# A change to a kernel

A Trainium2 kernel in raw Bass. Each change is traced through the code before it is run; then its result is given, and at the end why.

## The inputs

From the reference program:

~~~python
kernel_name = 'mk_macaron_d2_jaxref_r8_45e3f5'
~~~

The reference program's inputs, by name, type and shape:

~~~text
L0_attn_x: float32 [1, 1024, 256]
L0_attn_Wq: float32 [256, 256]
L0_attn_bq: float32 [256]
L0_attn_Wk: float32 [256, 256]
L0_attn_bk: float32 [256]
L0_attn_Wv: float32 [256, 256]
L0_attn_bv: float32 [256]
L0_attn_Wo: float32 [256, 256]
L0_attn_bo: float32 [256]
L0_ffn_gate_w: float32 [2, 256]
L0_ffn_w_gate: float32 [2, 1024, 256]
L0_ffn_w_up: float32 [2, 1024, 256]
L0_ffn_w_down: float32 [2, 256, 1024]
L1_attn_in_proj_w: float32 [1344, 256]
L1_attn_conv_w: float32 [768, 1, 4]
L1_attn_conv_b: float32 [768]
L1_attn_dt_bias: float32 [64]
L1_attn_A_log: float32 [64]
L1_attn_D: float32 [64]
L1_attn_norm_w: float32 [512]
L1_attn_out_proj_w: float32 [256, 512]
L1_ffn_rw1: float32 [256, 128]
L1_ffn_rw2: float32 [128, 8]
L1_ffn_w1: float32 [8, 256, 1024]
L1_ffn_b1: float32 [8, 1024]
L1_ffn_w2: float32 [8, 1024, 256]
L1_ffn_b2: float32 [8, 256]
~~~

## The kernel

This version passes the check below. Parts that the changes do not touch are left out, as marked.

~~~python
from contextlib import ExitStack
import concourse.bass as bass
from concourse import mybir
F32 = mybir.dt.float32
F16 = mybir.dt.float16
BF16 = mybir.dt.bfloat16
I32 = mybir.dt.int32
U32 = mybir.dt.uint32
ALU = mybir.AluOpType
ACT = mybir.ActivationFunctionType
AX = mybir.AxisListType
P = 128
T = 1024
D = 256
NT = T // P
KD = D // P
FF = 1024
CF = FF // P
E0, E1 = 2, 8
TOP1, TOP2 = 1, 2
NB0 = T * TOP1 // P + E0 - 1
NB1 = T * TOP2 // P + E1 - 1
BANK = 512
# ... lines 24 to 29 left out
        self.sem, self.base = sem, base
# ... lines 31 to 34 left out
        self.eng, self.sem, self.n = eng, sem, 0
# ... lines 36 to 39 left out
class Region:
    def __init__(self, tensor, size):
        self.tensor, self.size, self.at = tensor, size, 0
    def take(self, shape, dt, parts=P):
        n = 1
        for s in shape:
            n *= s
        width = {F32: 4, I32: 4, U32: 4, F16: 2, BF16: 2}[dt]
        size = (n * width + 31) // 32 * 32
        assert self.at + size <= self.size, ("region is full", self.at + size, self.size)
        ap = self.tensor[0:parts, self.at // 4:(self.at + size) // 4]
        if dt != F32:
            ap = ap.bitcast(dt)
        self.at += size
        ap = ap[:, 0:n]
        if len(shape) > 1:
            names = "abcd"[:len(shape)]
            ap = ap.rearrange(f"p ({' '.join(names)}) -> p {' '.join(names)}", **dict(zip(names, shape)))
        return ap
class Ctx:
# ... lines 60 to 62 left out
    def sem(self, name, total):
        if name not in self.sems:
            self.sems[name], self.counted[name] = self.stack.enter_context(self.nc.semaphore(name)), 0
        self.counted[name] += total
        return Count(self.sems[name], self.counted[name] - total)
    def sb(self, name, shape, dt):
        return self.stack.enter_context(self.nc.sbuf_tensor(name, shape, dt))
def layernorm_stage(c, x_done, x_count, XN):
# ... lines 71 to 74 left out
    s_hi = c.sem("ln_hi", NT)
    s_lo = c.sem("ln_lo", NT)
    X, XTh, XTl = c.X, c.XTh, c.XTl
    stats, mv, veps, sd, rstd = c.ln_stats, c.ln_mv, c.ln_veps, c.ln_sd, c.ln_rstd
    def dve(eng):
        link = c.dve_link
        eng.wait_ge(*x_done(x_count))
        for t in range(NT):
            ins = eng.bn_stats(stats[:, t, :], X[:, t, :])
        link(ins)
        for t in range(NT):
            ins = eng.bn_aggr(mv[:, t, :], stats[:, t, :])
        link(ins)
        eng.tensor_scalar(veps[:, :], mv[:, :, 1], EPS, None, ALU.add).then_inc(s_var.sem, 1)
        eng.wait_ge(*s_sd(1))
        link(eng.reciprocal(rstd[:, :], sd[:, :]))
        for t in range(NT):
            eng.tensor_scalar(XN[:, t, :], X[:, t, :], mv[:, t, 0:1], rstd[:, t:t + 1],
                              ALU.subtract, ALU.mult).then_inc(s_xn.sem, 1)
        for t in range(NT):
            eng.wait_ge(*s_hi(t + 1))
            eng.tensor_tensor(XTl[:, :, t * P:(t + 1) * P], pst(t), XTh[:, :, t * P:(t + 1) * P],
                              ALU.subtract).then_inc(s_lo.sem, 1)
    def pst(t):
        return c.bank(6 + t % 2)[:, 0:D].rearrange("p (k t) -> p k t", k=KD)
    def act(eng):
        eng.wait_ge(*s_var(1))
        eng.activation(sd[:, :], veps[:, :], ACT.Sqrt).then_inc(s_sd.sem, 1)
        for t in range(NT):
            eng.wait_ge(*s_tps(t + 1))
            eng.activation(XTh[:, :, t * P:(t + 1) * P], pst(t), ACT.Copy).then_inc(s_hi.sem, 1)
    def pe(eng):
        for t in range(NT):
            eng.wait_ge(*s_xn(t + 1))
            if t >= 2:
                eng.wait_ge(*s_lo(t - 1))
# ... lines 111 to 113 left out
    return dict(dve=dve, act=act, pe=pe, xn=s_xn, hi=s_hi, lo=s_lo)
def split_weights(c, jobs, stage, hi_engine=None, lo_engine=None, after=None):
    chunks = []
    for src, hi, lo in jobs:
        n = src.shape[1]
        w = min(n, stage.shape[2])
        for a in range(0, n, w):
            chunks.append((src, hi, lo, a, min(w, n - a)))
    n = len(chunks)
    s_in = [c.sem(("alone" if hi_engine is None else "split") + f"_in{i}", 16 * ((n + 1 - i) // 2)) for i in range(2)]
    s_hi = c.sem("split_hi", n)
    s_lo = c.sem("split_lo", n)
    def sync(eng):
        for i, (src, hi, lo, a, w) in enumerate(chunks):
            if i < 2 and after is not None:
                eng.wait_ge(*after)
            if i >= 2:
                eng.wait_ge(*s_lo(i - 1))
            eng.dma_start(stage[0:src.shape[0], i % 2, 0:w], src[:, a:a + w]).then_inc(s_in[i % 2].sem, 16)
    def hi_part(eng):
        for i, (src, hi, lo, a, w) in enumerate(chunks):
            eng.wait_ge(*s_in[i % 2](16 * (i // 2 + 1)))
            p = src.shape[0]
            if hi_engine == "act":
                ins = eng.activation(hi[:, a:a + w], stage[0:p, i % 2, 0:w], ACT.Copy)
            else:
                ins = eng.tensor_copy(hi[:, a:a + w], stage[0:p, i % 2, 0:w])
            ins.then_inc(s_hi.sem, 1)
            if hi_engine == lo_engine:
                lo_step(eng, i)
    def lo_step(eng, i):
        src, hi, lo, a, w = chunks[i]
        eng.wait_ge(*s_hi(i + 1))
        eng.tensor_tensor(lo[:, a:a + w], stage[0:src.shape[0], i % 2, 0:w], hi[:, a:a + w],
                          ALU.subtract).then_inc(s_lo.sem, 1)
# ... lines 149 to 151 left out
    def alone(eng, begin, end):
        if after is not None:
            eng.wait_ge(*after)
        for i in range(begin, end + 2):
            if i >= begin + 2:
                eng.wait_ge(*s_in[i % 2](16 * (i // 2)))
                src, hi, lo, a, w = chunks[i - 2]
                eng.tensor_copy(hi[:, a:a + w], stage[0:src.shape[0], i % 2, 0:w]).then_inc(s_hi.sem, 1)
                lo_step(eng, i - 2)
                eng.wait_ge(*s_lo(i - 1))
            if i < end:
                src, hi, lo, a, w = chunks[i]
                eng.dma_start(stage[0:src.shape[0], i % 2, 0:w], src[:, a:a + w]).then_inc(s_in[i % 2].sem, 16)
    if hi_engine is None:
        return dict(alone=alone, done=s_lo, count=len(chunks))
    progs = {"sync": sync, hi_engine: hi_part}
# ... lines 168 to 174 stand in the diff
    NYG = 4
    lg = region.take([NT, E], F32)
    sm = region.take([NT, 4], F32)
    pr = region.take([NT, E], F32)
    ex = region.take([NT, E], F32)
    cand = region.take([NT, E], F32)
    mk = [region.take([NT, E], F32) for _ in range(TOPK)]
    mk16 = [region.take([NT, E], F16) for _ in range(TOPK)]
    wk = region.take([TOPK, NT], F32)
    wkh = region.take([TOPK, NT], F32)
    slotf = region.take([TOPK, NT], F32)
    sloti = region.take([TOPK, NT], U32)
# ... lines 187 to 196 left out
    h = region.take([2, FF], F32)
# ... lines 198 to 201 left out
    if not gated:
# ... lines 203 to 206 left out
        act_e = region.take([TOPK, E], F32)
        coefT = region.take([T], F32, parts=2 * E)
    n = lambda name, total: c.sem("moe_" + name, total)
    s_hid = n("hid", 0 if gated else T // BANK)
    s_hida = n("hida", 0 if gated else T // BANK)
# ... lines 212 to 218 left out
    s_sc = n("sc", 16 * NT * TOPK)
# ... lines 220 to 222 left out
    s_xl = n("xl", NB if gated else 2 * NB)
    s_h1 = n("h1", NB)
    s_a = n("a", NB if gated else 0)
# ... lines 226 to 232 left out
    s_yg = [n(f"yg{i}", 16 * (NT * TOPK // NYG)) for i in range(NYG)]
    s_add = n("add", NT * TOPK)
    s_xd = n("xd", NT)
    s_cf = n("cf", 0 if gated else 1)
    s_cft = n("cft", 0 if gated else 1)
    s_cfc = n("cfc", 0 if gated else T // BANK)
    s_bt = n("bt", 0 if gated else NT)
    s_bts = n("bts", 0 if gated else NT)
    HALVES = T // BANK
    def pe(eng):
        L["pe"](eng)
        for ready in W["router_ready"]:
            eng.wait_ge(*ready)
        if gated:
            eng.wait_ge(*L["lo"](NT))
            for t in range(NT):
                tok = slice(t * P, (t + 1) * P)
                i = 0
                for k in range(KD):
                    for a, b in ((c.XTh, W["gh"]), (c.XTh, W["gl"]), (c.XTl, W["gh"])):
# ... lines 253 to 256 left out
        else:
            for s in range(HALVES):
                eng.wait_ge(*L["lo"]((s + 1) * NT // HALVES))
                tok = slice(s * BANK, (s + 1) * BANK)
                i = 0
                for k in range(KD):
                    for a, b in ((W["r1h"], c.XTh), (W["r1l"], c.XTh), (W["r1h"], c.XTl)):
# ... lines 264 to 266 left out
            for t in range(NT):
                eng.wait_ge(*s_hida(t // (NT // HALVES) + 1))
                ins = eng.matmul(c.bank(5)[:, t * E:(t + 1) * E], hid[:, t * P:(t + 1) * P], W["r2"],
# ... lines 270 to 272 left out
        for t in range(NT):
            out = c.bank(4)[:, t * E:(t + 1) * E]
            todo = [(c.before16, k, t) for k in range(TOPK)] + [(c.ones16, k, u) for u in range(t) for k in range(TOPK)]
            for i, (m, k, u) in enumerate(todo):
                eng.matmul(out, m[:, :], mk16[k][:, u, :], start=(i == 0), stop=(i == len(todo) - 1))
        for k in range(TOPK):
# ... lines 279 to 282 left out
        if not gated:
# ... lines 284 to 289 left out
            W["bias_pe"](eng)
        eng.wait_ge(*s_eb(1))
        def turn_x(b, p):
            eng.wait_ge(*s_xg[p](16 * (b // 2 + 1) if isinstance(b, int) else b * 8 + 16 - 8 * p))
            if not isinstance(b, int) or b > 0:
                eng.wait_ge(*s_xl(b if gated else 2 * b))
# ... lines 296 to 298 left out
        def first(b, p):
            e = eng.value_load(ebi[0:1, bass.ds(b, 1)], min_val=0, max_val=E - 1)
            eng.wait_ge(*s_xl(b + 1 if gated else 2 * b + 2))
            mats = W["first"]
            for m, (wh, wl, row) in enumerate(mats):
                for s in range(FF // BANK):
                    out = c.bank(2 * m + s) if gated else c.bank(2 * p + s)
                    i, last = 0, 3 * KD - 1 + (row is not None)
                    if row is not None:
                        eng.matmul(out, selb[:, p, :], row[:, s * BANK:(s + 1) * BANK], start=True, stop=False)
                        i = 1
                    for k in range(KD):
                        at = bass.ds(e * (KD * FF) + (k * FF + s * BANK), BANK)
                        for a, w in ((xgh, wh), (xgh, wl), (xgl, wh)):
                            ins = eng.matmul(out, a[:, p, k, :], w[:, at], start=(i == 0), stop=(i == last))
# ... lines 314 to 323 left out
        def second(b, p, first_use=False):
# ... lines 325 to 327 left out
            w2h, w2l = W["second"]
            i = 0
            for q in range(2):
                eng.wait_ge(*s_hl(2 * b + q + 1))
                for j in range(half):
                    at = bass.ds(e * (CF * D) + (q * half + j) * D, D)
                    for a, w in ((hTh, w2h), (hTh, w2l), (hTl, w2h)):
                        ins = eng.matmul(c.bank(6)[:, 0:D], a[:, q * half + j, :], w[:, at],
# ... lines 336 to 338 left out
        for ready in W["block_ready"]:
            eng.wait_ge(*ready)
        def step(b, p, first_use=False, x=True):
# ... lines 342 to 345 left out
            second(b, p, first_use)
# ... lines 347 to 357 left out
        second(NB - 1, 0)
        if not gated:
            for t in range(NT):
                if t >= 2:
                    eng.wait_ge(*s_bts(t - 1))
                eng.matmul(c.bank(t % 2)[:, 0:D], coefT[:, t * P:(t + 1) * P], W["cb"], start=True, stop=True)\
                    .then_inc(s_bt.sem, 1)
    assert NB % 2 == 1
    def act(eng):
        L["act"](eng)
        if not gated:
            for s in range(HALVES):
                eng.wait_ge(*s_hid(s + 1))
                eng.activation(hid[:, s * BANK:(s + 1) * BANK], c.bank(s), ACT.Gelu).then_inc(s_hida.sem, 1)
        eng.wait_ge(*s_d(1))
        eng.activation(ex[:, :, :], lg[:, :, :], ACT.Exp).then_inc(s_ex.sem, 1)
        if not gated:
            eng.wait_ge(*s_cft(1))
# ... lines 376 to 381 stand in the diff
        def block_act(b, p):
            eng.wait_ge(*s_h1(b + 1))
            if gated:
                eng.activation(h[:, p, :], c.banks(0, 2), ACT.Silu).then_inc(s_a.sem, 1)
            else:
                eng.activation(h[:, p, :], c.banks(2 * p, 2), ACT.Gelu).then_inc(s_h.sem, 1)
        def block_h(b, p):
            for q in range(2):
                eng.wait_ge(*s_ht(2 * b + q + 1))
                eng.activation(hTh[:, q * 4:q * 4 + 4, :], c.bank(4 + q).rearrange("p (j t) -> p j t", j=4), ACT.Copy)\
                    .then_inc(s_hh.sem, 1)
        def step(b, p, x=True):
            block_h(b, p)
            block_act(b + 1, 1 - p)
            if x:
                block_x(b + 2, p)
        block_x(0, 0)
        block_x(1, 1)
        block_act(0, 0)
        with eng.Fori(0, NB // 2 - 1) as i:
            step(2 * i, 0)
            step(2 * i + 1, 1)
        step(NB - 3, 0)
        step(NB - 2, 1, x=False)
        block_h(NB - 1, 0)
    def dve(eng):
        L["dve"](eng)
        link = c.dve_link
        full3 = lambda ap: ap.unsqueeze(2).to_broadcast([P, NT, E])
        eng.wait_ge(*s_lg(1))
        lgp = c.bank(5)[:, 0:NE].rearrange("p (t e) -> p t e", e=E)
        link(eng.tensor_reduce(sm[:, :, 0], lgp, AX.X, ALU.max))
        eng.tensor_tensor(lg[:, :, :], lgp, full3(sm[:, :, 0]), ALU.subtract).then_inc(s_d.sem, 1)
        eng.wait_ge(*s_ex(1))
        link(eng.tensor_reduce(sm[:, :, 1], ex[:, :, :], AX.X, ALU.add))
        link(eng.reciprocal(sm[:, :, 2], sm[:, :, 1]))
        link(eng.tensor_tensor(pr[:, :, :], ex[:, :, :], full3(sm[:, :, 2]), ALU.mult))
        for k in range(TOPK):
            link(eng.tensor_reduce(wk[:, k, :], pr[:, :, :], AX.X, ALU.max))
            link(eng.tensor_tensor(tmp[:, :, :], pr[:, :, :], full3(wk[:, k, :]), ALU.is_equal))
            link(eng.scalar_tensor_tensor(cand[:, :, :], tmp[:, :, :], -16.0, c.iota_e[E], ALU.mult, ALU.add))
            link(eng.tensor_reduce(sm[:, :, 3], cand[:, :, :], AX.X, ALU.min))
            link(eng.tensor_tensor(mk[k][:, :, :], cand[:, :, :], full3(sm[:, :, 3]), ALU.is_equal))
            if k + 1 < TOPK:
                link(eng.scalar_tensor_tensor(pr[:, :, :], mk[k][:, :, :], -4.0, pr[:, :, :], ALU.mult, ALU.add))
        for k in range(TOPK):
# ... lines 428 to 432 left out
        if TOPK == 2:
# ... lines 434 to 437 left out
        link(eng.tensor_tensor(cmp8[:, :, :], nblk[:, 3, :].unsqueeze(2).to_broadcast([P, E, NT]),
                               c.step128[:, :].unsqueeze(1).to_broadcast([P, E, NT]), ALU.is_gt))
        link(eng.tensor_reduce(nblk[:, 0, :], cmp8[:, :, :], AX.X, ALU.add))
# ... lines 441 to 443 left out
        link(eng.tensor_tensor(nblk[:, 2, :], nblk[:, 1, :], nblk[:, 0, :], ALU.subtract))
        link(eng.tensor_scalar(nblk[:, 2, :], nblk[:, 2, :], float(P), None, ALU.mult))
        link(eng.tensor_tensor(full[:, :, :], c.bank(4)[:, 0:NE].rearrange("p (t e) -> p t e", e=E),
                               nblk[:, 2, :].unsqueeze(1).to_broadcast([P, NT, E]), ALU.add))
        for k in range(TOPK):
            link(eng.tensor_tensor(tmp[:, :, :], mk[k][:, :, :], full[:, :, :], ALU.mult))
            link(eng.tensor_reduce(slotf[:, k, :], tmp[:, :, :], AX.X, ALU.add))
        eng.tensor_copy(sloti[:, :, :], slotf[:, :, :]).then_inc(s_slot.sem, 1)
        link(eng.tensor_tensor(ebc[:, :, :], c.iota_b[:, 0:NB].unsqueeze(2).to_broadcast([P, NB, E]),
                               nblk[:, 1, :].unsqueeze(1).to_broadcast([P, NB, E]), ALU.is_ge))
        link(eng.tensor_reduce(ebf[:, :], ebc[:, :, :], AX.X, ALU.add))
        eng.tensor_scalar(ebi[:, :], ebf[:, :], float(E - 1), None, ALU.min).then_inc(s_eb.sem, 1)
        if not gated:
            link(eng.tensor_scalar(sel[:, :], ebf[0:2 * E, :], float(E - 1), c.row_expert[0:2 * E, :], ALU.min, ALU.is_equal))
            link(eng.tensor_copy(act_e[:, 0, :], cnt))
            link(eng.tensor_scalar(act_e[:, :, :], act_e[:, :, :], 0.5, None, ALU.is_gt))
            for k in range(TOPK):
                link(eng.tensor_scalar(tmp[:, :, :], mk[k][:, :, :], -1.0, 1.0, ALU.mult, ALU.add))
                link(eng.tensor_tensor(tmp[:, :, :], tmp[:, :, :], act_e[:, k, :].unsqueeze(1).to_broadcast([P, NT, E]), ALU.mult))
                for a, m in ((0, tmp), (E, mk[k])):
                    dst = coef[:, :, a:a + E]
                    if k == 0:
                        link(eng.tensor_tensor(dst, m[:, :, :], full3(wk[:, k, :]), ALU.mult))
                    else:
                        link(eng.tensor_tensor(cand[:, :, :], m[:, :, :], full3(wk[:, k, :]), ALU.mult))
# ... lines 469 to 474 stand in the diff
                eng.tensor_copy(selb[:, p, :], sel[:, bass.ds(b, 1)].to_broadcast([2 * E, P])).then_inc(s_xl.sem, 1)
            eng.tensor_tensor(xgl[:, p, :, :], c.bank(7)[:, 0:D].rearrange("p (k t) -> p k t", k=KD), xgh[:, p, :, :],
                              ALU.subtract).then_inc(s_xl.sem, 1)
        def block_gate(b, p):
            if gated:
                eng.wait_ge(*s_a(b + 1))
                eng.tensor_tensor(h[:, p, :], h[:, p, :], c.banks(2, 2), ALU.mult).then_inc(s_h.sem, 1)
        def block_h(b, p):
            for q in range(2):
                eng.wait_ge(*s_hh(2 * b + q + 1))
                eng.tensor_tensor(hTl[:, q * 4:q * 4 + 4, :], c.bank(4 + q).rearrange("p (j t) -> p j t", j=4),
                                  hTh[:, q * 4:q * 4 + 4, :], ALU.subtract).then_inc(s_hl.sem, 1)
# ... lines 487 to 509 left out
        for t in range(NT):
            for k in range(TOPK):
                g = t * TOPK + k
                eng.wait_ge(*s_yg[g % NYG](16 * (g // NYG + 1)))
                eng.scalar_tensor_tensor(c.X[:, t, :], yg[:, g % NYG, :], wkh[:, k, t:t + 1], c.X[:, t, :],
                                         ALU.mult, ALU.add).then_inc(s_add.sem, 1)
                eng.wait_ge(*s_add(g + 1))
            if not gated:
                eng.wait_ge(*s_bt(t + 1))
                eng.scalar_tensor_tensor(c.X[:, t, :], c.bank(t % 2)[:, 0:D], 0.5, c.X[:, t, :], ALU.mult, ALU.add)\
# ... lines 520 to 522 left out
    def pool(eng):
# ... lines 524 to 526 left out
        for t in range(NT):
            for k in range(TOPK):
                eng.indirect_dma_start(c.xg_dram[0:NB * P, :], bass.IndirectOffsetOnAxis(ap=sloti[:, k, t:t + 1], axis=0),
                                       XN[:, t, :], None).then_inc(s_sc.sem, 16)
        if meanwhile is not None:
            meanwhile(eng)
        for p in range(2):
            eng.wait_ge(*s_ys[p](16 * ((NB + 1 - p) // 2)))
        for t in range(NT):
            for k in range(TOPK):
                g = t * TOPK + k
# ... lines 538 to 541 left out
    def sync(eng):
        eng.wait_ge(*s_sc(16 * NT * TOPK))
        def load(b, p, free=True):
            if free:
                eng.wait_ge(*s_xt(b - 1))
            eng.dma_start(xg[:, p, :], c.xg_dram[bass.ds(b * P, P), :]).then_inc(s_xg[p].sem, 16)
        def store(b, p):
            eng.wait_ge(*s_yo(b + 1))
            eng.dma_start(c.yg_dram[bass.ds(b * P, P), :], yo[:, p, :]).then_inc(s_ys[p].sem, 16)
        load(0, 0, False)
        load(1, 1, False)
        load(2, 0)
        with eng.Fori(0, NB // 2 - 1) as i:
            load(2 * i + 3, 1)
            store(2 * i, 0)
            load(2 * i + 4, 0)
            store(2 * i + 1, 1)
        store(NB - 3, 0)
        store(NB - 2, 1)
        store(NB - 1, 0)
    return dict(pe=pe, act=act, dve=dve, pool=pool, sync=sync, done=s_xd, count=NT)
def l1_weights(c, A, stage, w1_split, w2_stored, w1_h, w1_l, w2_h, w2_l, rr_h, rr_l, rw2, brow, cb, region, after):
    b1l = region.take([FF], F16, parts=E1)
    split = split_weights(c, [(A["b1row"], brow[0:E1, :], b1l)], stage, "pool", "pool")
    n = lambda name, total: c.sem("bias_" + name, total)
    s_in = n("in", 16 * 4)
# ... lines 568 to 579 left out
    def sync(eng):
        for w in after:
            eng.wait_ge(*w)
        eng.dma_start(rw2, A["rw2"]).then_inc(s_in.sem, 16)
        eng.dma_start(gb[:, :, :], A["b1col"].rearrange("p (e c) -> p e c", e=E1)).then_inc(s_in.sem, 16)
        eng.dma_start(b2s, A["b2"]).then_inc(s_in.sem, 16)
        eng.dma_start(cb[E1:2 * E1, :], A["b2"]).then_inc(s_in.sem, 16)
        split["sync"](eng)
        for w in w2_stored:
            eng.wait_ge(*w)
        half = w2_h.shape[1] // 2
        for a in (0, half):
            for dst, src in ((w2_h, "w2h_dram"), (w2_l, "w2l_dram")):
                eng.dma_start(dst[:, a:a + half], A[src][:, a:a + half]).then_inc(s_w2.sem, 16)
        eng.wait_ge(*split["done"](1))
        eng.dma_start(brow[E1:2 * E1, :], b1l).then_inc(s_row.sem, 16)
    def bias_act(eng):
        eng.wait_ge(*s_in(64))
        eng.activation(gb[:, :, :], gb[:, :, :], ACT.Gelu).then_inc(s_g.sem, 1)
    def bias_pe(eng):
# ... lines 600 to 602 left out
        for e in range(E1):
            for j in range(CF):
                at = slice(e * CF * D + j * D, e * CF * D + (j + 1) * D)
                for g, w in ((gz_h, w2_h), (gz_h, w2_l), (gz_l, w2_h)):
                    ins = eng.matmul(c.bank(6)[0:E1, 0:D], g[:, e, j, :], w[:, at], start=(i == 0), stop=(i == last))
# ... lines 608 to 610 left out
    def bias_dve(eng):
# ... lines 612 to 618 left out
        for e in range(E1):
            ins = eng.tensor_tensor(diag(gz_l, e), gb[:, e, :], diag(gz_h, e), ALU.subtract)
# ... lines 621 to 623 left out
    stage_ = dict(sync=sync, pool=split["pool"])
    W = dict(r1h=rr_h, r1l=rr_l, r2=rw2, router_ready=[w1_split["done"](1), s_in(64)], first=[(w1_h, w1_l, brow)], second=(w2_h, w2_l),
             block_ready=[w1_split["done"](w1_split["count"]), s_w2(64), s_row(16)], cb=cb,
             bias_pe=bias_pe, bias_act=bias_act, bias_dve=bias_dve)
    return stage_, W
# ... lines 629 to 634 left out
def attention_weights(c, A, region):
    mats, jobs = {}, []
    for m in ("wq", "wk", "wv", "wo"):
        mats[m] = tuple(region.take([KD * D], F16) for _ in range(2))
        jobs.append((A[m], *mats[m]))
    return {m: tuple(x.rearrange("p (k e) -> p k e", k=KD) for x in v) for m, v in mats.items()}, jobs
def attention_stage(c, x_done, x_count, A, region, mats, mats_ready, stage, stage_free, before_heads):
# ... lines 642 to 652 left out
    at = region.at
    qk = {m: tuple(region.take([KD, T], F16) for _ in range(2)) for m in ("wq", "wk")}
    region.at = at
    pt = region.take([RING, BANK], F32)
    ct = region.take([2, T], F32, parts=VW)
    region.at = max(region.at, at + 4 * KD * T * 2)
# ... lines 659 to 663 left out
    zero = region.take([1], F16)
# ... lines 665 to 671 left out
    L = layernorm_stage(c, x_done, x_count, XN)
# ... lines 673 to 707 left out
    def sync(eng):
        eng.wait_ge(*x_done(x_count))
# ... lines 710 to 713 left out
        for j, (m, order) in enumerate((("wq", (0, 0, 1)), ("wk", (0, 1, 0)))):
            for e in range(KD):
                eng.wait_ge(*s_pl(4 * j + 2 * e + 2))
                for g, part in enumerate(order):
# ... lines 718 to 720 left out
        def load(h, p, first_use=False):
            if not first_use:
                eng.wait_ge(*s_st((h - 1) * NP))
            for m, dst in (("wq", qs), ("wk", ks)):
                src = A[m + "_dram"][:, bass.ds(h * DK, DK), :]
                eng.dma_start(dst[0:QK_ROWS, p, :], src).then_inc(s_ld[p].sem, 16)
# ... lines 727 to 731 left out
        def w2_in(h, p):
            eng.dma_start(stage[:, p, :], A["w2"][:, bass.ds(h * W2_CHUNK, W2_CHUNK)]).then_inc(s_wi[p].sem, 16)
        def w2_out(h, p):
            for dst, src in (("w2h_dram", w2h), ("w2l_dram", w2l)):
                eng.dma_start(A[dst][:, bass.ds(h * W2_CHUNK, W2_CHUNK)], src[:, p, :]).then_inc(s_ws[p].sem, 16)
# ... lines 737 to 752 left out
        for e in range(KD):
            eng.dma_start(num[:, e, :], A["num_dram"][e * P:(e + 1) * P, :]).then_inc(s_bk.sem, 16)
            heads = H0 // KD
            eng.dma_start(den[:, e, :], A["den_dram"][e * heads:(e + 1) * heads, :].unsqueeze(1)
                          .to_broadcast([heads, DK, T])).then_inc(s_bk.sem, 16)
    def pe(eng):
        L["pe"](eng)
        eng.wait_ge(*mats_ready)
        for j, (m, e, s) in enumerate(PROJ):
            tok = slice(s * BANK, (s + 1) * BANK)
            eng.wait_ge(*L["lo"]((s + 1) * NT // 2))
            if j >= 2:
                eng.wait_ge(*s_pl(j - 1))
            wh, wl = mats[m]
# ... lines 767 to 866 left out
    def act(eng):
        L["act"](eng)
        eng.wait_ge(*s_c(64))
        for j, (m, e, s) in enumerate(PROJ):
            eng.wait_ge(*s_pj(j + 1))
            b = 0 if m == "wq" else 1
            eng.activation(qk[m][0][:, e, s * BANK:(s + 1) * BANK], c.bank(j % 2), ACT.Identity, bias=bias[:, b, e:e + 1])\
                .then_inc(s_ph.sem, 1)
        def row(h, p):
            eng.wait_ge(*s_mr(h + 1))
            slot = (p + NT) % 2
            eng.activation(qs[MAX_ROW:MAX_ROW + 1, p, :], c.banks(2 * slot, 2)[MAX_ROW:MAX_ROW + 1, :], ACT.Copy)\
                .then_inc(s_mc.sem, 1)
        def head(h, p, first_use=False, last=False):
            for j, (k, a, w) in enumerate(PIECES):
                eng.wait_ge(*s_st(h * NP + j + 1))
                if not first_use or j >= RING:
                    eng.wait_ge(*s_pv(h * NP + j - RING + 1))
                eng.activation(pt[:, j % RING, 0:w], c.bank(4 + j % 2)[:, 0:w], ACT.Exp, scale=DK ** -0.5).then_inc(s_ex.sem, 1)
            if not last:
                row(h + 1, 1 - p)
        row(0, 0)
        head(0, 0, True)
        head(1, 1)
        with eng.Fori(1, H0 // 2 - 1) as i:
            head(2 * i, 0)
            head(2 * i + 1, 1)
        head(H0 - 2, 0)
        head(H0 - 1, 1, last=True)
        for k in range(KD):
            eng.wait_ge(*s_nm(k + 1))
            eng.activation(c.XTh[:, k, :], num[:, k, :], ACT.Copy).then_inc(s_nh.sem, 1)
    def dve(eng):
# ... lines 900 to 915 left out
        for j, (m, e, s) in enumerate(PROJ):
# ... lines 917 to 919 left out
            eng.scalar_tensor_tensor(qk[m][1][:, e, tok], c.bank(j % 2), bias[:, b, e:e + 1], qk[m][0][:, e, tok],
                                     ALU.add, ALU.subtract).then_inc(s_pl.sem, 1)
# ... lines 922 to 925 left out
        def maxima(h, p):
            for u in range(NT):
                slot = (p + u) % 2
                eng.wait_ge(*s_sm(h * NT + u + 1))
                eng.tensor_reduce(mx[:, p, u:u + 1], c.banks(2 * slot, 2)[:, 0:(u + 1) * P], AX.X, ALU.max).then_inc(s_mx.sem, 1)
# ... lines 931 to 954 left out
        for k in range(KD):
            eng.wait_ge(*s_nh(k + 1))
            eng.tensor_tensor(c.XTl[:, k, :], num[:, k, :], c.XTh[:, k, :], ALU.subtract).then_inc(s_nl.sem, 1)
        for t in range(NT):
            eng.wait_ge(*s_o(t + 1))
            eng.tensor_tensor(c.X[:, t, :], c.bank(t % 2)[:, 0:D], c.X[:, t, :], ALU.add).then_inc(s_oa.sem, 1)
            eng.wait_ge(*s_oa(t + 1))
            eng.tensor_tensor(c.X[:, t, :], c.X[:, t, :], bo[:, :], ALU.add).then_inc(s_xd.sem, 1)
    def pool(eng):
# ... lines 964 to 977 left out
        def split_w2(h, p, first_use=False):
# ... lines 979 to 982 left out
            eng.tensor_tensor(w2h[:, p, :], stage[:, p, :], zero32[:, :].to_broadcast([P, W2_CHUNK]), ALU.add).then_inc(s_wh.sem, 1)
            eng.wait_ge(*s_wh(h + 1))
            eng.tensor_tensor(w2l[:, p, :], stage[:, p, :], w2h[:, p, :], ALU.subtract).then_inc(s_wl.sem, 1)
# ... lines 986 to 994 left out
    return dict(pe=pe, act=act, dve=dve, pool=pool, sync=sync, done=s_xd, count=NT,
                w2_stored=[s_ws[p](16 * H0) for p in range(2)])
# ... lines 997 to 1009 left out
    return dict(w2h_dram=(P, E1 * CF * D, F16), w2l_dram=(P, E1 * CF * D, F16), wq_dram=(3, H0 * DK, T, F16), wk_dram=(3, H0 * DK, T, F16), num_dram=(H0 * DK, T, F32), den_dram=(H0, T, F32))
# ... lines 1011 to 1016 left out
def mixer_stage(c, x_done, x_count, A, region, region2, stage, after):
    n = lambda name, total: c.sem("mix_" + name, total)
    take, take2 = region.take, region2.take
    wo_h, wo_l = (take2([INTER // P * D], F16) for _ in range(2))
    wg_h, wg_l = (take2([KD * (INTER + NH)], F16) for _ in range(2))
    at = region2.at
    wx_h, wx_l = (take2([KD * XC], F16) for _ in range(2))
    end = region2.at
    region2.at = at
# ... lines 1026 to 1028 left out
    region2.at = max(end, region2.at)
    at = region2.at
    XN = take2([NT, D], F32)
    region2.at = at
    v = take2([2, T], F32)
    th = take2([2, T], F32)
    region2.at = at
# ... lines 1036 to 1041 left out
    region2.at = at + 4 * 4 * T
# ... lines 1043 to 1121 left out
    def sync(eng):
        for w in after:
            eng.wait_ge(*w)
        eng.wait_ge(*x_done(x_count))
        for dst, name in ((conv[:, :, :], "mix_conv"), (vec[:, :, :], "mix_vec"), (masks[:, :, :], "mix_masks")):
            eng.dma_start(dst, A[name].rearrange("p (a b) -> p a b", a=dst.shape[1])).then_inc(s_c.sem, 16)
        eng.dma_start(low[:, :], A["mix_low"]).then_inc(s_c.sem, 16)
        split["sync"](eng)
        eng.wait_ge(*s_ed(1))
        eng.wait_ge(*s_bl(3))
        eng.wait_ge(*s_tc(8))
        eng.dma_start(normw[:, :], A["mix_norm"]).then_inc(s_nw.sem, 16)
    three = lambda x, w: ((x[0], w[0]), (x[0], w[1]), (x[1], w[0]))
    def pe(eng):
        L["pe"](eng)
        xT = (c.XTh, c.XTl)
        eng.wait_ge(*split["done"](split["count"]))
# ... lines 1139 to 1148 left out
        for ch in range(NX):
            if ch >= 2:
                eng.wait_ge(*s_cv(ch - 1))
            for q in range(T // BANK):
                eng.wait_ge(*L["lo"]((q + 1) * NT // 2))
# ... lines 1154 to 1228 left out
        def gate(t, first):
# ... lines 1230 to 1237 left out
        def tile(t, p, first=False, last=False):
# ... lines 1239 to 1267 left out
    def act(eng):
# ... lines 1269 to 1277 left out
        def turned(ch):
            for q in range(2):
                eng.wait_ge(*s_tp(2 * ch + q + 1))
                src = c.bank(4 + q).rearrange("p (t n) -> p t n", t=4)
                if ch < 4:
                    eng.activation(xt[:, 4 * q:4 * q + 4, ch * P:(ch + 1) * P], src, ACT.Copy).then_inc(s_tc.sem, 1)
# ... lines 1284 to 1294 left out
        for i, ch in enumerate((4, 5)):
            eng.wait_ge(*s_si(ch + 1))
            eng.activation(tiles(2 * i), v[:, ch % 2, :].rearrange("p (t n) -> p t n", t=NT), ACT.Copy).then_inc(s_bh.sem, 1)
# ... lines 1298 to 1308 left out
        def m_hi(t, u, first):
# ... lines 1310 to 1312 left out
            eng.activation(mh[:, u % 2, :, :].rearrange("p h l -> p (h l)"), lx[:, u % 2, :], ACT.Copy).then_inc(s_mh.sem, 1)
        def state(t, k):
            eng.wait_ge(*s_s(2 * t + k + 1))
            eng.activation(Sh[:, :], S[:, :], ACT.Copy).then_inc(s_sh.sem, 1)
        def y_hi(t):
            eng.wait_ge(*s_yt(t + 1))
            eng.activation(yT[:, 0, :, :], c.bank(7).rearrange("p (k t) -> p k t", t=P), ACT.Copy).then_inc(s_yh.sem, 1)
# ... lines 1320 to 1322 left out
        def x_hi(t, p):
            eng.wait_ge(*s_xf(t + 1))
            eng.activation(xhl[:, p, :, 0:HD], xf.rearrange("p (h d) -> p h d", d=HD), ACT.Copy).then_inc(s_xh.sem, 1)
        def tile(t, p, first=False, last=False):
# ... lines 1327 to 1330 left out
            eng.activation(xddh[:, :], xf, ACT.Copy).then_inc(s_xdh.sem, 1)
# ... lines 1332 to 1356 left out
    def dve(eng):
# ... lines 1358 to 1362 left out
        over_t = lambda i: vec[:, i, :].unsqueeze(1).to_broadcast([P, NT, NH])
# ... lines 1364 to 1396 left out
        for i, ch in enumerate((4, 5)):
# ... lines 1398 to 1400 left out
            eng.tensor_tensor(bc[:, :, 2 * i + 1, :], v[:, ch % 2, :].rearrange("p (t n) -> p t n", t=NT), bc[:, :, 2 * i, :],
                              ALU.subtract).then_inc(s_bl.sem, 1)
        eng.wait_ge(*s_bh(3))
        for q in range(2):
            ins = eng.tensor_tensor(bc[:, 4 * q:4 * q + 4, 5, :], c.bank(4 + q).rearrange("p (t n) -> p t n", t=4),
                                    bc[:, 4 * q:4 * q + 4, 4, :], ALU.subtract)
# ... lines 1407 to 1417 left out
        per_head = lambda ap, t: ap[:, bass.ds(t, 1), :].rearrange("p o h -> p (o h)").unsqueeze(2).to_broadcast([P, NH, HD])
        def dt_x(t, p):
# ... lines 1420 to 1422 left out
            eng.tensor_tensor(xhl[:, p, :, HD:], heads(xf), xhl[:, p, :, 0:HD], ALU.subtract).then_inc(s_xl.sem, 1)
        def decay_x(t, first):
# ... lines 1425 to 1429 left out
            eng.tensor_tensor(xddl[:, :], xf, xddh[:, :], ALU.subtract).then_inc(s_xdl.sem, 1)
        def times_g(t, u):
            eng.wait_ge(*s_lx(t * UNITS + u + 1))
            x = lx[:, u % 2, :].rearrange("p (h l) -> p h l", l=Q)
            eng.tensor_tensor(x, x, gm[:, :].unsqueeze(1).to_broadcast([P, HU, Q]), ALU.mult).then_inc(s_m.sem, 1)
        def m_lo(t, u, first):
            eng.wait_ge(*s_mh(t * UNITS + u + 1))
            eng.tensor_tensor(ml[:, u % 2, :, :].rearrange("p h l -> p (h l)"), lx[:, u % 2, :],
                              mh[:, u % 2, :, :].rearrange("p h l -> p (h l)"), ALU.subtract).then_inc(s_ml.sem, 1)
        def state(t, k):
            tot = etot[:, k, bass.ds(t, 1), :].rearrange("p o h -> p (o h)").unsqueeze(2).to_broadcast([P, NH, HD])
# ... lines 1441 to 1445 left out
            eng.tensor_tensor(Sl[:, :], S[:, :], Sh[:, :], ALU.subtract).then_inc(s_sl.sem, 1)
# ... lines 1447 to 1469 left out
        def output(t):
            eng.wait_ge(*s_yh(t + 1))
            eng.tensor_tensor(yT[:, 1, :, :], c.bank(7).rearrange("p (k t) -> p k t", t=P), yT[:, 0, :, :], ALU.subtract)\
                .then_inc(s_yl.sem, 1)
            eng.wait_ge(*s_o(t + 1))
            x = c.X[:, bass.ds(t, 1), :].rearrange("p o d -> p (o d)")
            eng.tensor_tensor(x, x, c.bank(3)[:, 0:D], ALU.add).then_inc(s_xd.sem, 1)
        def g_masked(t):
            eng.wait_ge(*s_g(t + 1))
            for k in range(2):
                rows = slice(k * Q, (k + 1) * Q)
# ... lines 1481 to 1483 left out
        def tile(t, p, first=False, last=False):
# ... lines 1485 to 1520 left out
    def pool(eng):
# ... lines 1522 to 1530 left out
        def tile(t, p, first=False):
# ... lines 1532 to 1535 left out
            for u in range(UNITS):
                if not (first and u < 2):
                    eng.wait_ge(*s_sg(t * UNITS + u - 1))
                x = a[:, bass.ds(t, 1), u * HU:(u + 1) * HU].rearrange("p o h -> p (o h)").unsqueeze(2).to_broadcast([P, HU, Q])
                eng.tensor_tensor(prod[:, u % 2, :].rearrange("p (h l) -> p h l", l=Q), x,
                                  low[:, :].unsqueeze(1).to_broadcast([P, HU, Q]), ALU.mult).then_inc(s_pr.sem, 1)
                if u == 2 and not first:
                    rstd(t - 1)
                if u == 3:
                    x = xt[:, bass.ds(t, 1), :].rearrange("p o (h d) -> p (o h) d", d=HD)
                    eng.wait_ge(*s_xf(t + 1))
                    eng.tensor_tensor(x, x, vec[:, 2, :].unsqueeze(2).to_broadcast([P, NH, HD]), ALU.mult).then_inc(s_xd2.sem, 1)
# ... lines 1548 to 1553 left out
    return dict(pe=pe, act=act, dve=dve, pool=pool, sync=sync, done=s_xd, count=NT)
def mixer_layouts(v):
# ... lines 1556 to 1562 left out
    return dict(
# ... lines 1564 to 1574 left out
W1_FIRST = 14
def program(nc, A, out, stages="fafmsm"):
    with ExitStack() as stack:
# ... lines 1578 to 1581 left out
        c.X = c.sb("X", [P, NT, D], F32)
# ... lines 1583 to 1587 left out
        iota = c.sb("iota", [P, NT * E0 + NT * E1 + 32 + NT + 1], F32)
        a = NT * E0
        b = a + NT * E1
        c.iota_e = {E0: iota[:, 0:a].rearrange("p (t e) -> p t e", e=E0), E1: iota[:, a:b].rearrange("p (t e) -> p t e", e=E1)}
        c.iota_b = iota[:, b:b + 32]
        c.step128 = iota[:, b + 32:b + 32 + NT]
        c.row_expert = iota[:, b + 32 + NT:b + 33 + NT]
        c.ln_stats = c.sb("ln_stats", [P, NT, 6], F32)
        c.ln_mv = c.sb("ln_mv", [P, NT, 2], F32)
        c.ln_veps = c.sb("ln_veps", [P, NT], F32)
        c.ln_sd = c.sb("ln_sd", [P, NT], F32)
        c.ln_rstd = c.sb("ln_rstd", [P, NT], F32)
        stage = c.sb("stage", [P, 2, 1024], F32)
        small = c.sb("small", [P, 512], F32)
        smallr = Region(small, 2048)
        size0 = 4 * 3 * E0 * KD * FF + 2048 + 672
# ... lines 1604 to 1610 stand in the diff
        s_out = c.sem("stored", 16 * NT)
        s_link = c.sem("dve_link", 0)
        c.zeroed = s_zero(16)
        c.xg_dram = A["xg_dram"]
        c.yg_dram = A["yg_dram"]
        r0 = Region(mem0, size0)
        gate_h, gate_l, up_h, up_l, down_h, down_l = (r0.take([E0 * KD * FF], F16) for _ in range(6))
        rg_h, rg_l = (smallr.take([KD, E0], F16) for _ in range(2))
        r1 = Region(mem1, 4 * E1 * KD * FF)
        w1_h, w1_l = (r1.take([E1 * KD * FF], F16) for _ in range(2))
        r2 = Region(mem2, 4 * E1 * CF * D)
# ... lines 1622 to 1638 stand in the diff
        mixer_at = 0
        n_l0, n_l1 = 0, 0
        l1_ready = False
# ... lines 1642 to 1648 stand in the diff
                    keep = Region(mem0, size0)
                    brow = keep.take([FF], F16, parts=2 * E1)
                    cb = keep.take([D], F32, parts=2 * E1)
                    mixer_at = keep.at
                    weights, W1 = l1_weights(c, A, stage, split1, w2_stored, w1_h, w1_l, w2_h, w2_l, rr_h, rr_l, rw2, brow, cb, keep,
                                             [done(count), split1["done"](split1["count"])])
                    progs.append(weights)
                    l1_at = keep.at
                reg = Region(mem0, size0)
                reg.at = l1_at
                st = moe_stage(c, done, count, E1, TOP2, NB1, False, W1, reg)
                W1 = dict(W1, bias_pe=lambda e: None, bias_act=lambda e: None, bias_dve=lambda e: None)
            elif kind == "a":
                st = attention_stage(c, done, count, A, Region(mem2, mats_at), mats, split0["done"](split0["count"]),
                                     stage, split1["done"](split1["count"]),
                                     lambda eng: split1["alone"](eng, W1_FIRST, split1["count"]))
                w2_stored = st["w2_stored"]
            elif kind == "s":
                reg = Region(mem0, size0)
                reg.at = mixer_at
                half = Region(mem2, 4 * E1 * CF * D)
                half.at = half.size // 2
                st = mixer_stage(c, done, count, A, reg, half, stage, [split1["done"](split1["count"])])
            progs.append(st)
            if kind == "s" and l1_ready:
                s_back = c.sem("w2l_back", 16)
                def back(eng, mixed=st["done"](st["count"])):
                    eng.wait_ge(*mixed)
                    eng.dma_start(w2_l, A["w2l_dram"]).then_inc(s_back.sem, 16)
                progs.append(dict(sync=back))
                W1 = dict(W1, block_ready=W1["block_ready"] + [s_back(16)])
            done, count = st["done"], st["count"]
# ... lines 1681 to 1694 stand in the diff
                for t in range(NT):
                    eng.wait_ge(*done(count - NT + t + 1))
                    eng.dma_start(out[t * P:(t + 1) * P, :], c.X[:, t, :]).then_inc(s_out.sem, 16)
                eng.wait_ge(*s_out(16 * NT))
            @block.scalar
            def _(eng):
                for g in progs:
                    if "act" in g:
# ... lines 1703 to 1721 stand in the diff
            @block.gpsimd
            def _(eng):
                for g in progs:
                    if "pool" in g:
                        g["pool"](eng)
def layouts(v):
    import numpy as np
    f = lambda a: np.ascontiguousarray(a, dtype=np.float32) if a.dtype == np.float32 else np.ascontiguousarray(a)
    v = {k: np.asarray(a) for k, a in v.items()}
    io = np.concatenate([np.tile(np.arange(E0), NT), np.tile(np.arange(E1), NT), np.arange(32), np.arange(NT) * P])
    j = np.arange(P)
    d = dict(
        x=v["L0_attn_x"].reshape(T, D),
        gate=v["L0_ffn_gate_w"].reshape(E0, KD, P).transpose(2, 1, 0).reshape(P, KD * E0),
        w_gate=v["L0_ffn_w_gate"].reshape(E0, FF, KD, P).transpose(3, 0, 2, 1).reshape(P, -1),
        w_up=v["L0_ffn_w_up"].reshape(E0, FF, KD, P).transpose(3, 0, 2, 1).reshape(P, -1),
        w_down=v["L0_ffn_w_down"].reshape(E0, D, CF, P).transpose(3, 0, 2, 1).reshape(P, -1),
        rw1=v["L1_ffn_rw1"].reshape(KD, P, P).transpose(1, 0, 2).reshape(P, -1),
        rw2=v["L1_ffn_rw2"],
        w1=v["L1_ffn_w1"].reshape(E1, KD, P, FF).transpose(2, 0, 1, 3).reshape(P, -1),
# ... lines 1742 to 1746 left out
        before=(j[:, None] < j[None, :]).astype(np.float32),
# ... lines 1748 to 1752 left out
def build(nc, arrays, stages="fafmsm"):
    A = {k: nc.dram_tensor(f"in_{k}", a.shape, mybir.dt.from_np(a.dtype), kind="ExternalInput").ap() for k, a in arrays.items()}
    scratch = dict(xg_dram=(NB1 * P, D, F32), yg_dram=(NB1 * P, D, F32), **attention_scratch())
    for k, (*shape, dt) in scratch.items():
        A[k] = nc.dram_tensor(k, tuple(shape), dt, kind="Internal").ap()
# ... lines 1758 to 1767 left out
~~~

## The check

Each version is built for the chip and then run in the instruction-level simulator with its race detector on. The run must end, and the outputs must be finite and agree with the reference within bounds. A version can fail by a data race, a semaphore race, a deadlock, NaN or inf, wrong values, a read of memory that it has not written, or a refusal by the build. The simulator fills memory that was never written with NaN and refuses most reads of bytes that still belong to an earlier tile.

## Change 1, to the kernel above

~~~diff
--- before.py
+++ after.py
@@ -168,7 +168,30 @@
     if hi_engine != lo_engine:
         progs[lo_engine] = lo_part
     return dict(progs, done=s_lo, count=len(chunks))
-def moe_stage(c, x_done, x_count, E, TOPK, NB, gated, W, region, meanwhile=None):
+def first_weights(c, A, raw, router, router_raw, mats):
+    s_in = [c.sem(f"split_in{i}", 16 * 4) for i in range(len(mats))]
+    s_hi = c.sem("split_hi", 1 + len(mats))
+    s_lo = c.sem("split_lo", 1 + len(mats))
+    size = mats[0][1].shape[1]
+    def sync(eng):
+        for i, (src, hi, lo) in enumerate(mats):
+            for j in range(4):
+                at = slice(j * size // 4, (j + 1) * size // 4)
+                eng.dma_start(raw[:, i, at], src[:, at]).then_inc(s_in[i].sem, 16)
+    def router_dve(eng):
+        eng.tensor_copy(router[0], router_raw).then_inc(s_hi.sem, 1)
+        eng.wait_ge(*s_hi(1))
+        eng.tensor_tensor(router[1], router_raw, router[0], ALU.subtract).then_inc(s_lo.sem, 1)
+    def act(eng):
+        for i, (src, hi, lo) in enumerate(mats):
+            eng.wait_ge(*s_in[i](64))
+            eng.activation(hi, raw[:, i, :], ACT.Copy).then_inc(s_hi.sem, 1)
+    def dve(eng):
+        for i, (src, hi, lo) in enumerate(mats):
+            eng.wait_ge(*s_hi(i + 2))
+            eng.tensor_tensor(lo, raw[:, i, :], hi, ALU.subtract).then_inc(s_lo.sem, 1)
+    return dict(sync=sync, router_dve=router_dve, act=act, dve=dve, done=s_lo, count=1 + len(mats))
+def moe_stage(c, x_done, x_count, E, TOPK, NB, gated, W, region, meanwhile=None, weights_act=None, weights_dve=None):
     XN = region.take([NT, D], F32)
     L = layernorm_stage(c, x_done, x_count, XN)
     NE = NT * E
@@ -376,6 +399,8 @@
             for s in range(HALVES):
                 eng.activation(coefT[:, s * BANK:(s + 1) * BANK], c.bank(s)[0:2 * E, :], ACT.Copy).then_inc(s_cfc.sem, 1)
             W["bias_act"](eng)
+        if weights_act is not None:
+            weights_act(eng)
         def block_x(b, p):
             eng.wait_ge(*s_xt(b + 1))
             eng.activation(xgh[:, p, :, :], c.bank(7)[:, 0:D].rearrange("p (k t) -> p k t", k=KD), ACT.Copy).then_inc(s_xh.sem, 1)
@@ -469,6 +494,8 @@
                         link(eng.tensor_tensor(dst, dst, cand[:, :, :], ALU.add))
             eng.sem_inc(s_cf.sem, 1)
             W["bias_dve"](eng)
+        if weights_dve is not None:
+            weights_dve(eng)
         def block_x(b, p):
             eng.wait_ge(*s_xh(b + 1))
             if not gated:
@@ -1604,7 +1631,8 @@
         mem0 = c.sb("mem0", [P, size0 // 4], F32)
         mem1 = c.sb("mem1", [P, E1 * KD * FF], F32)
         mem2 = c.sb("mem2", [P, E1 * CF * D], F32)
-        s_const = c.sem("const", 48)
+        zero = mem1[:, 3 * E0 * KD * FF:3 * E0 * KD * FF + D]
+        s_const = c.sem("const", 64)
         s_x = c.sem("x_loaded", 16 * NT)
         s_zero = c.sem("xg_zeroed", 16)
         s_z = c.sem("zeros_made", 3)
@@ -1622,17 +1650,20 @@
         w2_h, w2_l = (r2.take([E1 * CF * D], F16) for _ in range(2))
         rr_h, rr_l = (smallr.take([KD, P], F16) for _ in range(2))
         rw2 = smallr.take([E1], F32)
+        router_raw = smallr.take([KD * E0], F32)
         flat = lambda ap: ap.rearrange("p a b -> p (a b)")
         mats_r = Region(mem2, 4 * E1 * CF * D)
         mats_r.at = mats_r.size - 4 * KD * D * 4
         mats_at = mats_r.at
         mats, mat_jobs = attention_weights(c, A, mats_r)
-        split0 = split_weights(c, [(A["gate"], rg_h.rearrange("p a b -> p (a b)"), rg_l.rearrange("p a b -> p (a b)")),
-                                         (A["w_gate"], gate_h, gate_l), (A["w_up"], up_h, up_l),
-                                         (A["w_down"], down_h, down_l), *mat_jobs], stage, "act", "dve")
-        progs = [split0]
-        W0 = dict(gh=rg_h, gl=rg_l, router_ready=[split0["done"](1)], first=[(gate_h, gate_l, None), (up_h, up_l, None)],
-                  second=(down_h, down_l), block_ready=[split0["done"](split0["count"] - 4)])
+        flat2 = lambda ap: ap.rearrange("p a b -> p (a b)")
+        raw = mem1[:, 0:3 * E0 * KD * FF].rearrange("p (i n) -> p i n", i=3)
+        first = first_weights(c, A, raw, (flat2(rg_h), flat2(rg_l)), router_raw,
+                              [(A["w_gate"], gate_h, gate_l), (A["w_up"], up_h, up_l), (A["w_down"], down_h, down_l)])
+        split0 = split_weights(c, mat_jobs, stage, "act", "dve", after=s_z(3))
+        W0 = dict(gh=rg_h, gl=rg_l, router_ready=[first["done"](1)], first=[(gate_h, gate_l, None), (up_h, up_l, None)],
+                  second=(down_h, down_l), block_ready=[first["done"](first["count"])])
+        progs = [dict(sync=lambda eng: (first["sync"](eng), split0["sync"](eng)))]
         split1 = split_weights(c, [(A["rw1"], flat(rr_h), flat(rr_l)), (A["w1"], w1_h, w1_l)], stage,
                                after=split0["done"](split0["count"]))
         done, count = s_x, 16 * NT
@@ -1642,7 +1673,9 @@
         for n, kind in enumerate(stages):
             if kind == "f":
                 st = moe_stage(c, done, count, E0, TOP1, NB0, True, W0, Region(mem2, mats_at),
-                               (lambda eng: split1["alone"](eng, 0, W1_FIRST)) if n == 0 else None)
+                               (lambda eng: split1["alone"](eng, 0, W1_FIRST)) if n == 0 else None,
+                               (lambda eng: (first["act"](eng), split0["act"](eng))) if n == 0 else None,
+                               (lambda eng: (first["dve"](eng), split0["dve"](eng))) if n == 0 else None)
             elif kind == "m":
                 if not l1_ready:
                     l1_ready = True
@@ -1681,14 +1714,15 @@
         with nc.Block() as block:
             @block.sync
             def _(eng):
-                for t in range(NT):
-                    eng.dma_start(c.X[:, t, :], A["x"][t * P:(t + 1) * P, :]).then_inc(s_x.sem, 16)
+                eng.dma_start(router_raw, A["gate"]).then_inc(s_const.sem, 16)
                 eng.dma_start(c.ident[:, :], A["ident"]).then_inc(s_const.sem, 16)
                 eng.dma_start(iota[:, :], A["iota"]).then_inc(s_const.sem, 16)
                 eng.dma_start(stage[:, 0, 0:P], A["before"]).then_inc(s_const.sem, 16)
+                for t in range(NT):
+                    eng.dma_start(c.X[:, t, :], A["x"][t * P:(t + 1) * P, :]).then_inc(s_x.sem, 16)
                 eng.wait_ge(*s_z(3))
-                zero = mem1[:, 0:NB1 * D].rearrange("p (b d) -> p b d", d=D)
-                eng.dma_start(A["xg_dram"].rearrange("(b p) d -> p b d", p=P), zero).then_inc(s_zero.sem, 16)
+                eng.dma_start(A["xg_dram"].rearrange("(b p) d -> p b d", p=P), zero[:, :].unsqueeze(1).to_broadcast([P, NB1, D]))\
+                    .then_inc(s_zero.sem, 16)
                 for g in progs:
                     if "sync" in g:
                         g["sync"](eng)
@@ -1703,19 +1737,20 @@
                         g["act"](eng)
             @block.vector
             def _(eng):
-                eng.memset(mem1[:, 0:NB1 * D], 0.0).then_inc(s_z.sem, 1)
+                eng.memset(zero[:, :], 0.0).then_inc(s_z.sem, 1)
                 eng.memset(c.ones16[:, :], 1.0).then_inc(s_z.sem, 1)
-                eng.wait_ge(*s_const(48))
+                eng.wait_ge(*s_const(64))
                 eng.tensor_copy(c.before16[:, :], stage[:, 0, 0:P]).then_inc(s_z.sem, 1)
                 eng.wait_ge(*s_z(3))
                 c.dve_link = Chain(eng, s_link.sem)
+                first["router_dve"](eng)
                 for g in progs:
                     if "dve" in g:
                         g["dve"](eng)
             @block.tensor
             def _(eng):
                 eng.wait_ge(*s_z(3))
-                eng.wait_ge(*s_const(48))
+                eng.wait_ge(*s_const(64))
                 for g in progs:
                     if "pe" in g:
                         g["pe"](eng)
~~~

### Trace

1. Hunks in order.
- New `first_weights`: semaphores `split_in0..2` (64 each), `split_hi` and `split_lo` (4 each); twelve DMAs into `raw`; splits on ACT and DVE. `moe_stage` gains two callbacks.
- ACT and DVE of `moe_stage`: the callbacks run after routing and before the block loop.
- `program`: `zero` becomes a 256-column slice of `mem1`; `s_const` totals 64.
- `router_raw` is taken from `small`; `raw` lies in `mem1`; `split0` keeps only the four attention matrices, with `after=s_z(3)`; `W0` waits on `first`; `progs` starts with a sync-only entry.
- The first `f` stage receives the callbacks.
- Sync block: gate is loaded early, X after the constants, and the zero fill reads a broadcast source.
- Vector and tensor blocks: smaller memset, waits of 64, `router_dve`.

2. Shapes and space. E0*KD*FF = 2*2*1024 = 4096. `raw` is `mem1[:, 0:12288]` as [128, 3, 4096]; `zero` is columns 12288 to 12543; `mem1` has 16384 columns. Each raw DMA moves 1024 columns, j = 0..3. In `small`: two router halves at 32 bytes, two rr halves at 512, rw2 at 32, `router_raw` at 32 (16 rounded up), together 1152 of 2048. All fit, and `raw` and `zero` do not overlap.

3. Who writes `router_raw` before it is read? `eng.dma_start(router_raw, A["gate"])` adds 16 to `s_const`. DVE passes `eng.wait_ge(*s_const(64))` before `router_dve`. Four DMAs add up to 64, so only the complete set meets it. The router's lo half waits `s_hi(1)`. ACT's increments of `split_hi` come after `eng.wait_ge(*s_d(1))`, which follows router matmuls gated by `first["done"](1)`, so they cannot stand in for the router copy. Closed.

4. Zero fill. DVE's memset of `zero` is one of the three counts of `s_z`, and sync waits `s_z(3)`. The source repeats by broadcast, which the Trainium skill's DMA page allows for a source. `split1` later writes `w1_l` over `zero`: `w1_l` starts at column 8192, so `zero` is its f16 elements 8192 to 8703, chunk 8 of w1. That write is on Pool in `meanwhile`, after the scatters into `xg_dram`. Any wait on `c.zeroed` before those scatters would be in left-out lines 524 to 526. The old zero area also lay under the w1 hi half, and the change touches no pool line.

5. Can `split1` overwrite `raw` too early? It starts after `split0["done"](split0["count"])`. `split_lo` gives base 0 and total 4 to `first`, then base 4 and total 4 to `split0` (512 columns per matrix, so one chunk each). The wait is 8. DVE runs `first["dve"]` and then `split0["dve"]`, so 8 needs all three raw subtractions, and each follows its ACT read through `s_hi(i + 2)`. Closed by the count.

6. Is there a cycle? Sync runs the raw DMAs, then split0's DMAs: chunk 2 waits `split_lo` >= 5 and chunk 3 waits >= 6. These come from DVE after routing. Routing needs X, constants and the router halves, all issued earlier on sync. Pool's scatters need slots from DVE and the zero fill, also issued earlier. MoE's `load` follows on sync once split0 is issued. PE waits for `split_lo` >= 4. No engine waits on something behind itself.

7. `stage` reuse. `before` sits in `stage[:, 0, 0:P]` until DVE's copy, the third count of `s_z`. Chunks 0 and 1 of `split0` wait `after=s_z(3)`. Closed.

8. Now `split_in0` and `split_in1`. `first_weights` takes `split_in0` with total 64, base 0. `split_weights` with `hi_engine="act"` takes the same name, so its base is 64 and its total 32. On sync, `first["sync"]` issues four DMAs for i = 0, each `.then_inc(s_in[i].sem, 16)`, then four for i = 1 and four for i = 2. Immediately afterwards `split0["sync"]` at i = 0 executes `eng.wait_ge(*after)`, already met, and issues the wq chunk with `.then_inc(s_in[0].sem, 16)` on the same `split_in0`. Chunk 1 does likewise on `split_in1`.

9. Does anything hold the wq chunk until the four w_gate DMAs have landed? For i < 2 the only wait is `s_z(3)`; `s_lo(i - 1)` begins at i = 2. Nothing on sync waits for `split_in0` >= 64. Five DMAs, 80 counts, are therefore in flight on `split_in0`, and ACT waits in `first["act"]` with `eng.wait_ge(*s_in[i](64))`, i.e. >= 64.

10. Could one queue's order close it? The Trainium skill's DMA page says completion is not FIFO per issuing engine, and that two DMAs in flight sharing a semaphore let a wait pass early because the later one's engine completions fill the count. Here three w_gate quarters (48) plus wq (16) reach 64 with one quarter still outstanding; partial counts of several DMAs do so too. ACT would then copy `raw[:, 0, :]` with 1024 columns unordered against their DMA. The wq chunk is half as wide (512 columns), so it can also finish sooner. The same holds for i = 1 with wk.

11. Remaining waits. `split_in2` carries only its own 64, so w_down is safe. Split0's wait for chunk 0 is 64 + 16 = 80, reachable only by all five. Chunk 2 on `split_in0` waits for split0's first lo, which follows that 80, so it cannot join early. The ambiguity is confined to the two waits of 64 on `split_in0` and `split_in1`.

12. Weighing. Space, shapes, router, zero area and ordering of `raw` against `split1` hold. The fault is that ACT's wait for 64 can be met by different sets of increments, since split0's first chunk shares the semaphore with no ordering. That structure is present on every schedule, and the race detector should report it at the semaphore. The unordered read of `raw` is its consequence, and wrong values are only possible. The forecast is a semaphore race.

Verdict before the run: it fails with a semaphore race (chance of passing: 14 in 100).

### Result

The version failed with a semaphore race.

~~~text
SemaphoreRace: Activation (I-546) waits for semaphore $106 split_in0 >= 64, which can be met by SP (I-66) (incremented it to 16), SP (I-67) (incremented it to 32), SP (I-68) (incremented it to 48), SP (I-69) (incremented it to 64) and also by SP (I-67) (incremented it to 32), SP (I-68) (incremented it to 48), SP (I-69) (incremented it to 64), SP (I-79) (incremented it to 80): on hardware the wait may pass after either.
~~~

## Trying a fix

Steps 8 to 10 found it: Activation's `split_in0` >= 64 is met by I-66 to I-69, the four w_gate quarters, or by I-67 to I-69 plus I-79, the wq chunk that brings it to 80. The same slip on `split_in1` with wk is mended too.

~~~diff
--- before.py
+++ after.py
@@ -170,5 +170,5 @@
     return dict(progs, done=s_lo, count=len(chunks))
 def first_weights(c, A, raw, router, router_raw, mats):
-    s_in = [c.sem(f"split_in{i}", 16 * 4) for i in range(len(mats))]
+    s_in = [c.sem(f"alone_in{i}", 16 * 4) for i in range(len(mats))]
     s_hi = c.sem("split_hi", 1 + len(mats))
     s_lo = c.sem("split_lo", 1 + len(mats))
~~~

`split0` becomes the first user of `split_in0` and `split_in1`. `alone_in0` and `alone_in1` have `split1` as their other user, with base 64; its Pool DMAs follow `split_lo` >= 8, hence ACT's waits of 64. `alone_in2` replaces `split_in2`, so the number of semaphores stays the same, where new names might exceed the limit. No wait is added, so no cycle arises. The remaining risk is a hidden second fault, such as the zero area's ordering in left-out Pool lines. Chance of passing: 87 in 100.

The patched version stopped with an error in the simulator.

~~~text
RuntimeError: Attempt to update semaphore #106 alone_in0 in software dma but it must start at 0 and instead its value is 64
~~~

### A second try, on top of the first

The run shows that the first patch fell short: it stopped on a new error that the patch made, and it did not contradict the first cause. The message says that `alone_in0` must start at 0 for a software DMA and holds 64. SP's four w_gate DMAs added 4 * 16 = 64, and `split1["alone"]` then issues its own DMA from Pool on that semaphore. Ordering between the users does not help, since the value itself is refused. The name goes back to `split_in`, whose DMAs are all issued by SP in the printed code. The first fault can then be mended by order: SP does not issue the wq and wk chunks before the four quarters on their semaphore are counted. Waiting on SP for 64 on `split_in0` and `split_in1` supplies that without further semaphores.

~~~diff
--- before.py
+++ after.py
@@ -170,5 +170,5 @@
     return dict(progs, done=s_lo, count=len(chunks))
 def first_weights(c, A, raw, router, router_raw, mats):
-    s_in = [c.sem(f"alone_in{i}", 16 * 4) for i in range(len(mats))]
+    s_in = [c.sem(f"split_in{i}", 16 * 4) for i in range(len(mats))]
     s_hi = c.sem("split_hi", 1 + len(mats))
     s_lo = c.sem("split_lo", 1 + len(mats))
@@ -179,4 +179,6 @@
                 at = slice(j * size // 4, (j + 1) * size // 4)
                 eng.dma_start(raw[:, i, at], src[:, at]).then_inc(s_in[i].sem, 16)
+        for i in range(2):
+            eng.wait_ge(*s_in[i](64))
     def router_dve(eng):
         eng.tensor_copy(router[0], router_raw).then_inc(s_hi.sem, 1)
~~~

The wq and wk increments now come after all four that ACT's wait for 64 counts, so a value of 64 cannot be reached with a quarter missing. SP waits only for DMAs that it has already issued, and these wait for no engine, so no cycle arises. `alone_in0` starts at 0 again for Pool. SP holds back `split0` until these loads land. A hidden fault in left-out Pool lines remains possible. Chance of passing: 88 in 100.

The patched version passed the check.

The pass confirms that SP's two waits order the wq and wk chunks behind the quarters that ACT counts, in the simulator; the patched version was not run on a chip. It cures the fault. It gives up the overlap of `split0`'s first loads with the w_gate and w_up loads. Separate semaphore names, used by SP alone, would be another place to mend, if enough semaphores are left (not run). The first forecast took a base of 64 on `alone_in0` as harmless; the run refused it.

## Why change 1 failed

The deciding rule is from the Trainium skill's DMA page: completion is not FIFO per issuing engine, and DMAs in flight that share a semaphore can fill each other's count. A chip could read stale weights too (not run). Before the change `split0` was the first user of its pair, and `eng.wait_ge(*s_lo(i - 1))` kept one load in flight on each. The same page also asks that a DMA semaphore be 0 at its first DMA use.

The trace in hindsight. The forecast before the run was right, and steps 8 to 10 decided it. Step 11's claim for `split_in1` agrees with the code but is not in the message. Step 4 left the scatters' wait on the zero fill to left-out lines. The pass of the patched version, which keeps the same `zero`, `raw` and `router_raw`, settles the doubts of steps 2 to 6 for the simulator only.

To carry over. When a new DMA producer takes a semaphore name that later code also takes, check that the later user's first DMA waits for something that follows either the earlier user's last wait or all the increments which that wait counts. A higher base count does not separate DMAs that are in flight together. The first software DMA on a semaphore must also find it at 0, so loads from SP must not have left it raised by then. Later software DMAs may count on from earlier ones, as those on `s_sc` do when a second `moe_stage` takes the same name.
